# A change to a kernel

A Trainium2 kernel in Tile for eight cores. Each change is traced through the code before it is run; then its result is given, and at the end why.

## The inputs

From the reference program:

~~~python
kernel_name = 'mk_seq_postln_d1_jaxref_r4_80f470'
~~~

The reference program's inputs, by name, type and shape, before any split over the cores:

~~~text
L0_attn_x: bfloat16 [1, 4096, 256]
L0_attn_Wq: bfloat16 [256, 256]
L0_attn_Aq: bfloat16 [256, 8]
L0_attn_Bq: bfloat16 [8, 256]
L0_attn_Wk: bfloat16 [256, 256]
L0_attn_Ak: bfloat16 [256, 8]
L0_attn_Bk: bfloat16 [8, 256]
L0_attn_Wv: bfloat16 [256, 256]
L0_attn_Av: bfloat16 [256, 8]
L0_attn_Bv: bfloat16 [8, 256]
L0_attn_Wp: bfloat16 [256, 256]
L0_ffn_Wg: bfloat16 [256, 8]
L0_ffn_W1: bfloat16 [8, 256, 1024]
L0_ffn_b1: bfloat16 [8, 1024]
L0_ffn_W2: bfloat16 [8, 1024, 256]
L0_ffn_b2: bfloat16 [8, 256]
~~~

## The kernel

This version passes the check below. Lines that stand in the diff are not repeated here, as marked.

~~~python
import numpy as np
import ml_dtypes
import concourse.bass as bass
import concourse.tile as tile
from concourse import mybir
F32 = mybir.dt.float32
BF16 = mybir.dt.bfloat16
U32 = mybir.dt.uint32
# ... lines 9 to 48 stand in the diff
        cst = sb("cst")
        big = sb("big")
        xin = sb("xin", 2)
        wk = sb("wk", 2)
        ppool = sb("ppool", 4)
# ... lines 54 to 102 stand in the diff
            for e in range(0, 8, 2):
# ... lines 104 to 131 stand in the diff
                for ki in range(2):
                    nc.vector.tensor_copy(
                        wT[n][:, ki, :].rearrange("p (s g a d) -> p s g a d", s=2, g=2, a=4),
# ... lines 135 to 158 stand in the diff
                    nc.tensor.matmul(ps[:], lhsT=wT["q"][:, k, s * 128:(s + 1) * 128], rhs=xlT[:, k, :], start=(k == 0), stop=(k == 1))
                for q in range(4):
# ... lines 161 to 187 stand in the diff
                for kt in range(8 * qt):
                    for s in range(2):
                        for a in range(4):
                            if kt < WIN[8 * s + 2 * a + g]:
                                nd[g].append((s, kt, a))
            n = max(len(nd[0]), len(nd[1]))
            for i in range(0, n, 4):
                groups.append((None, [nd[0][i:i + 4], nd[1][i:i + 4]]))
            for s in range(2):
                for r in range(8):
                    kt = 8 * qt + r
# ... lines 199 to 255 stand in the diff
            mv = wk.tile([128, 2], F32, name="mv")
            nc.vector.bn_aggr(out=mv[:], in_=st[:])
            rs = wk.tile([128, 1], F32, name="rs")
            nc.vector.tensor_scalar(out=rs[:], in0=mv[:, 1:2], scalar1=1e-5, scalar2=None, op0=ALU.add)
            nc.gpsimd.tensor_tensor(out=rs[:], in0=rs[:], in1=eps[:], op=ALU.pow)
            nc.vector.tensor_scalar(out=dst, in0=src, scalar1=mv[:, 0:1], scalar2=rs[:], op0=ALU.subtract, op1=ALU.mult)
        srun = ctile([128, 4, 8], BF16, "srun")
        b1T = ctile([128, 64], F32, "b1T")
        st_qt = {}
        def post(qt, O):
            o0 = wk.tile([128, 272], F32, name="o0")
            nc.vector.tensor_copy(o0[:], O[0][:, 0:272])
            o1 = wk.tile([128, 16, 17], F32, name="o1")
            nc.vector.tensor_tensor(out=o1[:].rearrange("p h d -> p (h d)"), in0=o0[:], in1=O[1][:, 0:272], op=ALU.add)
            rl = wk.tile([128, 16], F32, name="rl")
# ... lines 271 to 292 stand in the diff
            lg = wk.tile([128, 8], F32, name="lg")
            nc.vector.tensor_copy(lg[:], ps[:, 0:8])
            v8 = wk.tile([128, 8], F32, name="v8")
            i8 = wk.tile([128, 8], U32, name="i8")
            nc.vector.max(out=v8[:], in_=lg[:])
            nc.vector.max_index(out=i8[:], in_max=v8[:], in_values=lg[:])
            i8f = wk.tile([128, 2], F32, name="i8f")
# ... lines 300 to 306 stand in the diff
            with tc.collective(replica_groups=GROUP, shared_outs=[allh[:]], sems=1) as cc:
                (recv,) = cc.sems
                cc.remote_dma_broadcast_einops(allh[:], ohs[:], remote_sem=recv, repeat="R p f -> S p R f")
                cc.wait_inc(recv, 16, acquire=[allh[:]])
            df = wk.tile([128, 1], F32, name="df")
            nc.vector.tensor_tensor(out=df[:], in0=v8[:, 1:2], in1=v8[:, 0:1], op=ALU.subtract)
            nc.gpsimd.tensor_tensor(out=df[:], in0=econ[:], in1=df[:], op=ALU.pow)
            gt = wk.tile([128, 2], F32, name="gt")
            nc.vector.tensor_scalar(out=gt[:, 0:1], in0=df[:], scalar1=1.0, scalar2=None, op0=ALU.add)
            nc.vector.reciprocal(gt[:, 0:1], gt[:, 0:1])
            nc.vector.tensor_tensor(out=gt[:, 1:2], in0=df[:], in1=gt[:, 0:1], op=ALU.mult)
            wf = wk.tile([128, 8], F32, name="wf")
            nc.vector.tensor_scalar(out=wf[:], in0=oh[:, 0, :], scalar1=gt[:, 0:1], scalar2=None, op0=ALU.mult)
            nc.vector.scalar_tensor_tensor(out=wf[:], in0=oh[:, 1, :], scalar=gt[:, 1:2], in1=wf[:], op0=ALU.mult, op1=ALU.add)
            sq = wk.tile([128, 8], BF16, name="sq")
            with nc.allow_low_precision(reason="counts up to 8 are exact"):
                nc.vector.tensor_reduce(out=sq[:], in_=allh[:].rearrange("p c e -> p e c"), op=ALU.add, axis=AX.X)
            if qt == 0:
                nc.vector.tensor_copy(srun[:, 0], sq[:])
# ... lines 326 to 334 stand in the diff
                nc.tensor.matmul(ps[:, 0:8], lhsT=ones_b, rhs=srun[:, qt - 1], start=False, stop=True)
# ... lines 336 to 349 stand in the diff
            for e in range(8):
                for cb in range(2):
                    ps = pM.tile([128, 512], F32, name="mm")
                    for c in range(4):
                        for k in range(2):
                            hc = (cb * 4 + c) * 128
# ... lines 356 to 368 stand in the diff
            with tc.collective(replica_groups=GROUP, shared_outs=[ob8[:]], sems=1) as cc:
                (recv,) = cc.sems
# ... lines 371 to 388 stand in the diff
~~~

## The check

Each version is built for the chip and then run in the instruction-level simulator with its race detector on. The run must end, and the outputs must be finite and agree with the reference within bounds. A version can fail by a data race, a semaphore race, a deadlock, NaN or inf, wrong values, a read of memory that it has not written, or a refusal by the build. The simulator fills memory that was never written with NaN and refuses most reads of bytes that still belong to an earlier tile. Tile gives a tile its slot at its first write; tiles of one tag take their slots in the order in which the code first writes them, while other ready work may be reordered; a deadlock over slots is found when the kernel is built. The race detector takes semaphore waits and drains, with what follows from them, as order. Queue order serves between TensorE's matmuls and transposes, except in the row-tile case below; on another engine it does not order a compute instruction's write after an earlier compute instruction's read, whatever the distance. It also counts as data races, when nothing orders them, two engines on one PSUM bank and 32-partition quadrant, reads included; two matmuls from different row tiles of one tiling mode into one bank and quadrant; and two Pool instructions in which different Q7 cores both read or both write the same 16 partitions, the cores being counted from each operand's start partition. A wait on an engine's compute instruction covers its earlier compute instructions. Most reads of SBUF or PSUM bytes last written under another tensor's name are refused, padding included.

## Change 1, to the kernel above

~~~diff
--- before.py
+++ after.py
@@ -9,40 +9,71 @@
 ALU = mybir.AluOpType
 ACT = mybir.ActivationFunctionType
 AX = mybir.AxisListType
+ENG = mybir.EngineType
 GROUP = [list(range(8))]
 T, D, H, E, HID = 4096, 256, 16, 8, 1024
 CAP = 1076.0
 SLOPES = [2.0 ** (-0.5 * (i + 1)) for i in range(H)]
-WIN = [min(32, int(np.ceil(100.0 / s / 128.0))) for s in SLOPES]
+WIN = [min(32, int(np.ceil(87.4 / s / 128.0))) for s in SLOPES]
 def input_shard_spec():
     return {}
+class Fill:
+    def __init__(self):
+        self.items, self.now = [], 0
+    def add(self, gen):
+        it = [gen, 0]
+        self.items.append(it)
+        return it
+    def step(self, budget):
+        self.now += 1
+        while budget > 0:
+            it = next((i for i in self.items if i[1] <= self.now), None)
+            if it is None:
+                return
+            budget -= self.pull(it)
+    def pull(self, it):
+        try:
+            r = next(it[0])
+        except StopIteration:
+            self.items.remove(it)
+            return 0
+        if r < 0:
+            it[1] = self.now - r
+            return 0
+        return r
+    def drain(self, it):
+        while it in self.items:
+            self.pull(it)
+    def drain_all(self):
+        while self.items:
+            self.drain(self.items[0])
 def kernel(tc, ins, outs):
     nc = tc.nc
     bf = ml_dtypes.bfloat16
     pid = nc.partition_id()
     x, out = ins["L0_attn_x"], outs[0]
-    ident_np = np.eye(128, dtype=np.float32)
-    c_ident = nc.inline_tensor(ident_np, name="c_ident")
     p = np.arange(128)[:, None]
     t16 = np.arange(16)[None, :]
-    mask_np = np.stack([(8 * t16 + c >= p) for c in range(8)]).astype(bf)
-    c_mask = nc.inline_tensor(np.ascontiguousarray(mask_np), name="c_mask")
+    mc_np = np.zeros((8, 128, 24), np.float32)
+    for c in range(8):
+        mc_np[c, :, :16] = (8 * t16 + c >= p)
+        mc_np[c, :, 16:16 + c] = 1.0
+    c_mc = nc.inline_tensor(mc_np.astype(bf), name="c_mc")
     j = (np.arange(32)[None, :] * 128 + np.arange(128)[:, None]).astype(np.float64)
     w_np = np.exp(-j[:, :, None] * np.array(SLOPES)[None, None, :])
     w_np = np.where(w_np < 1.2e-38, 0.0, w_np).astype(np.float32).reshape(128, 512)
+    cb_np = np.zeros((128, 128 + 264), np.float32)
+    cb_np[:, 0:128] = np.eye(128)
+    cb_np[:, 128:256] = (np.arange(128)[:, None] < np.arange(128)[None, :])
+    cb_np[:, 256:384] = 1.0
+    for a in range(4):
+        cb_np[:, 384 + a] = ((np.arange(128) % 64) // 16 == a)
+    c_b = nc.inline_tensor(cb_np.astype(bf), name="c_b")
     c_w = nc.inline_tensor(w_np.astype(bf), name="c_w")
-    misc_np = np.zeros((128, 128 + 128 + 8 + 8), np.float32)
-    misc_np[:, :128] = (np.arange(128)[:, None] < np.arange(128)[None, :])
-    misc_np[:, 128:256] = 1.0
-    for a in range(4):
-        misc_np[:, 256 + a] = ((np.arange(128) % 64) // 16 == a)
-    c_misc = nc.inline_tensor(misc_np.astype(bf), name="c_misc")
-    cless_np = np.zeros((8, 128, 8), np.float32)
-    for c in range(8):
-        cless_np[c, :, :c] = 1.0
-    c_cless = nc.inline_tensor(cless_np, name="c_cless")
-    iota_np = np.tile(np.arange(8, dtype=np.float32)[None], (128, 1))
-    c_iota = nc.inline_tensor(iota_np, name="c_iota")
+    cf_np = np.zeros((128, 136), np.float32)
+    cf_np[:, 0:128] = np.eye(128)
+    cf_np[:, 128:136] = np.arange(8)[None]
+    c_f = nc.inline_tensor(cf_np, name="c_f")
     from contextlib import ExitStack
     with ExitStack() as es:
         sb = lambda name, bufs=1: es.enter_context(tc.sbuf_pool(name=name, bufs=bufs))
@@ -54,49 +85,59 @@
         pS = es.enter_context(tc.psum_pool(name="pS", bufs=2))
         pO = es.enter_context(tc.psum_pool(name="pO", bufs=1))
         pM = es.enter_context(tc.psum_pool(name="pM", bufs=2))
+        es.enter_context(tc.manual_schedule(engines={ENG.PE, ENG.Activation}))
         def ctile(shape, dt, name):
             return cst.tile(shape, dt, name=name)
-        ident = ctile([128, 128], F32, "ident")
-        nc.sync.dma_start(out=ident[:], in_=c_ident[:, :])
+        cb = ctile([128, 392], BF16, "cb")
+        nc.sync.dma_start(out=cb[:], in_=c_b[:, :])
+        identb, ustrict, ones_b, bdm = cb[:, 0:128], cb[:, 128:256], cb[:, 256:384], cb[:, 384:388]
+        xl = ctile([128, 4, 256], BF16, "xl")
+        xq = x[0].rearrange("(q t c) d -> c t q d", t=128, c=8)
+        xv = x[0].rearrange("(m k p) d -> m p k d", p=128, k=8)
+        xp = [None] * 4
         wnat = {}
-        for i, n in enumerate("qkvp"):
+        for n in "qkvp":
             wnat[n] = ctile([128, 2, 256], BF16, "wn" + n)
-            (nc.sync, nc.scalar)[i % 2].dma_start(
-                out=wnat[n][:], in_=ins["L0_attn_W" + n][:, :].rearrange("(k p) i -> p k i", p=128))
         anat = ctile([128, 2, 3, 8], BF16, "anat")
         bnat = ctile([8, 3, 256], BF16, "bnat")
-        with nc.allow_non_contiguous_dma(reason="small lora factors"):
-            for i, n in enumerate("qkv"):
-                nc.scalar.dma_start(out=anat[:, :, i, :], in_=ins["L0_attn_A" + n][:, :].rearrange("(k p) r -> p k r", p=128))
-                nc.scalar.dma_start(out=bnat[:, i, :], in_=ins["L0_attn_B" + n][:, :])
-        xv = x[0].rearrange("(m k p) d -> m p k d", p=128, k=8)
-        xp = [None] * 4
-        def load_piece(m):
+        def load_w(eng, n):
+            eng.dma_start(out=wnat[n][:], in_=ins["L0_attn_W" + n][:, :].rearrange("(k p) i -> p k i", p=128))
+        def load_ab(eng, i):
+            with nc.allow_non_contiguous_dma(reason="small lora factors"):
+                eng.dma_start(out=anat[:, :, i, :], in_=ins["L0_attn_A" + "qkv"[i]][:, :].rearrange("(k p) r -> p k r", p=128))
+                eng.dma_start(out=bnat[:, i, :], in_=ins["L0_attn_B" + "qkv"[i]][:, :])
+        def load_piece(m, halves=1):
             xp[m] = xin.tile([128, 8, 256], BF16, name="xp")
-            nc.sync.dma_start(out=xp[m][:], in_=xv[m])
-        load_piece(0)
-        xl = ctile([128, 4, 256], BF16, "xl")
-        xq = x[0].rearrange("(q t c) d -> c t q d", t=128, c=8)
+            n = 8 // halves
+            for h in range(halves):
+                nc.sync.dma_start(out=xp[m][:, h * n:(h + 1) * n], in_=xv[m][:, h * n:(h + 1) * n])
+        load_ab(nc.scalar, 1)
+        load_w(nc.scalar, "k")
+        load_ab(nc.gpsimd, 0)
+        xp[0] = xin.tile([128, 8, 256], BF16, name="xp")
+        nc.sync.dma_start(out=xp[0][:, 0:4], in_=xv[0][:, 0:4])
+        load_w(nc.scalar, "q")
         nc.sync.dma_start(out=xl[:], in_=xq[bass.ds(pid, 1)].rearrange("o t q d -> (o t) q d"))
-        mask = ctile([128, 16], BF16, "mask")
-        nc.scalar.dma_start(out=mask[:], in_=c_mask[bass.ds(pid, 1)].rearrange("o p t -> (o p) t"))
+        load_ab(nc.gpsimd, 2)
+        load_w(nc.scalar, "v")
         wtab = ctile([128, 32, 16], BF16, "wtab")
         nc.scalar.dma_start(out=wtab[:], in_=c_w[:, :].rearrange("p (k h) -> p k h", h=16))
-        misc = ctile([128, 272], BF16, "misc")
-        nc.scalar.dma_start(out=misc[:], in_=c_misc[:, :])
-        ustrict, ones_b, bdm = misc[:, 0:128], misc[:, 128:256], misc[:, 256:260]
-        cless = ctile([128, 8], F32, "cless")
-        nc.scalar.dma_start(out=cless[:], in_=c_cless[bass.ds(pid, 1)].rearrange("o p t -> (o p) t"))
-        iota8 = ctile([128, 8], F32, "iota8")
-        nc.scalar.dma_start(out=iota8[:], in_=c_iota[:, :])
+        nc.sync.dma_start(out=xp[0][:, 4:8], in_=xv[0][:, 4:8])
+        mc = ctile([128, 24], BF16, "mc")
+        nc.gpsimd.dma_start(out=mc[:], in_=c_mc[bass.ds(pid, 1)].rearrange("o p t -> (o p) t"))
+        mask, cless = mc[:, 0:16], mc[:, 16:24]
+        load_w(nc.sync, "p")
         load_piece(1)
+        cf = ctile([128, 136], F32, "cf")
+        nc.sync.dma_start(out=cf[:], in_=c_f[:, :])
+        ident, iota8 = cf[:, 0:128], cf[:, 128:136]
         wg = ctile([128, 2, 8], BF16, "wg")
         b1n = ctile([64, 128], BF16, "b1n")
         b2n = ctile([8, 256], BF16, "b2n")
         with nc.allow_non_contiguous_dma(reason="small"):
-            nc.scalar.dma_start(out=wg[:], in_=ins["L0_ffn_Wg"][:, :].rearrange("(k p) e -> p k e", p=128))
-        nc.scalar.dma_start(out=b1n[:], in_=ins["L0_ffn_b1"][:, :].rearrange("e (c p) -> (e c) p", p=128))
-        nc.scalar.dma_start(out=b2n[:], in_=ins["L0_ffn_b2"][:, :])
+            nc.sync.dma_start(out=wg[:], in_=ins["L0_ffn_Wg"][:, :].rearrange("(k p) e -> p k e", p=128))
+        nc.sync.dma_start(out=b1n[:], in_=ins["L0_ffn_b1"][:, :].rearrange("e (c p) -> (e c) p", p=128))
+        nc.sync.dma_start(out=b2n[:], in_=ins["L0_ffn_b2"][:, :])
         w1 = big.tile([128, 8, 2, 1024], BF16, name="w1")
         w2 = big.tile([128, 8, 8, 256], BF16, name="w2")
         def load_ffn():
@@ -104,28 +145,31 @@
                 nc.sync.dma_start(out=w1[:, e:e + 2], in_=ins["L0_ffn_W1"][e:e + 2].rearrange("e (k p) h -> p e k h", p=128))
             for e in range(0, 8, 2):
                 nc.sync.dma_start(out=w2[:, e:e + 2], in_=ins["L0_ffn_W2"][e:e + 2].rearrange("e (c p) d -> p e c d", p=128))
-        identb = ctile([128, 128], BF16, "identb")
-        nc.vector.tensor_copy(identb[:], ident[:])
         wgf = ctile([128, 2, 8], F32, "wgf")
-        nc.vector.tensor_copy(wgf[:], wg[:])
         eps = ctile([128, 1], F32, "eps")
         nc.vector.memset(eps[:], -0.5)
         econ = ctile([128, 1], F32, "econ")
         nc.vector.memset(econ[:], float(np.e))
+        warm = ctile([128, 1], F32, "warm")
+        nc.scalar.activation(out=warm[:], in_=eps[:], func=ACT.Exp)
+        KT = [big.tile([128, 4096], BF16, name="KT%d" % s) for s in range(2)]
+        V = big.tile([128, 32, 16, 17], BF16, name="V")
+        Qbd = [big.tile([128, 4, 4, 128], BF16, name="Qbd%d" % s) for s in range(2)]
+        pdiag = [big.tile([128, 2, 4, 128], BF16, name="pd%d" % i) for i in range(8)]
         aT = ctile([8, 3, 256], BF16, "aT")
-        for i in range(3):
-            ps = pM.tile([128, 512], F32, name="mm")
-            for k in range(2):
-                nc.tensor.matmul(ps[0:8, k * 128:(k + 1) * 128], lhsT=anat[:, k, i, :], rhs=identb[:], start=True, stop=True)
+        wT = {n: ctile([128, 2, 256], BF16, "wT" + n) for n in "qkvp"}
+        def prep_a(i):
+            ps = pM.tile([128, 512], F32, name="mm")
+            for k in range(2):
+                nc.tensor.matmul(ps[0:8, k * 128:(k + 1) * 128], lhsT=anat[:, k, i, :], rhs=identb, start=True, stop=True)
             nc.vector.tensor_scalar(out=aT[:, i, :], in0=ps[0:8, 0:256], scalar1=2.0, scalar2=None, op0=ALU.mult)
-        wT = {}
-        for i, n in enumerate("qkvp"):
-            wT[n] = ctile([128, 2, 256], BF16, "wT" + n)
+        def prep_w(n):
+            i = "qkvp".index(n)
             ps = pM.tile([128, 512], F32, name="mm")
             for ki in range(2):
                 for ko in range(2):
                     o = ps[:, ki * 256 + ko * 128: ki * 256 + (ko + 1) * 128]
-                    nc.tensor.matmul(o, lhsT=wnat[n][:, ko, ki * 128:(ki + 1) * 128], rhs=identb[:], start=True, stop=(n == "p"), skip_group_check=True)
+                    nc.tensor.matmul(o, lhsT=wnat[n][:, ko, ki * 128:(ki + 1) * 128], rhs=identb, start=True, stop=(n == "p"), skip_group_check=True)
                     if n != "p":
                         nc.tensor.matmul(o, lhsT=bnat[:, i, ki * 128:(ki + 1) * 128], rhs=aT[:, i, ko * 128:(ko + 1) * 128], start=False, stop=True, skip_group_check=True)
             if n in "qk":
@@ -135,24 +179,18 @@
                         ps[:, ki * 256:(ki + 1) * 256].rearrange("p (s a g d) -> p s g a d", s=2, g=2, a=4))
             else:
                 nc.vector.tensor_copy(wT[n][:], ps[:].rearrange("p (k o) -> p k o", k=2))
-        KT = [big.tile([128, 4096], BF16, name="KT%d" % s) for s in range(2)]
-        V = big.tile([128, 32, 16, 17], BF16, name="V")
-        Qbd = [big.tile([128, 4, 4, 128], BF16, name="Qbd%d" % s) for s in range(2)]
-        pdiag = [big.tile([128, 2, 4, 128], BF16, name="pd%d" % i) for i in range(8)]
-        for i in range(8):
-            nc.gpsimd.memset(pdiag[i][:], 0.0)
-        nc.gpsimd.tensor_copy(V[:, :, :, 16], wtab[:])
-        def transposes(dst, srcs):
-            for n0 in range(0, len(srcs), 4):
-                for k in range(2):
-                    ps = pM.tile([128, 512], BF16, name="mm")
-                    nn = min(4, len(srcs) - n0)
-                    for n in range(nn):
-                        nc.tensor.transpose(ps[:, n * 128:(n + 1) * 128], srcs[n0 + n][:, k * 128:(k + 1) * 128], identb[:])
-                    nc.vector.tensor_copy(dst[:, k, n0 * 128:(n0 + nn) * 128], ps[:, 0:nn * 128])
+        def tr4(dst, srcs):
+            nn = len(srcs)
+            for k in range(2):
+                ps = pM.tile([128, 512], BF16, name="mm")
+                for n in range(nn):
+                    nc.tensor.transpose(ps[:, n * 128:(n + 1) * 128], srcs[n][:, k * 128:(k + 1) * 128], identb)
+                nc.vector.tensor_copy(dst[:, k, 0:nn * 128], ps[:, 0:nn * 128])
+                yield 270
         def do_q():
             xlT = big.tile([128, 2, 512], BF16, name="xlT")
-            transposes(xlT, [xl[:, q, :] for q in range(4)])
+            yield from tr4(xlT, [xl[:, q, :] for q in range(4)])
+            prep_w("q")
             for s in range(2):
                 ps = pM.tile([128, 512], F32, name="mm")
                 for k in range(2):
@@ -161,27 +199,32 @@
                     nc.vector.tensor_tensor(
                         out=Qbd[s][:, q], in0=ps[:, q * 128:(q + 1) * 128].unsqueeze(1).to_broadcast([128, 4, 128]),
                         in1=bdm.unsqueeze(2).to_broadcast([128, 4, 128]), op=ALU.mult)
-        def project(m):
-            xT = big.tile([128, 2, 1024], BF16, name="xT")
-            transposes(xT, [xp[m][:, k, :] for k in range(8)])
-            for nb in range(2):
-                for s in range(2):
-                    ps = pM.tile([128, 512], F32, name="mm")
+                yield 530
+        def project(m, nb, mid=None):
+            xT = big.tile([128, 2, 512], BF16, name="xT%d" % nb)
+            yield from tr4(xT, [xp[m][:, nb * 4 + k, :] for k in range(4)])
+            if mid:
+                mid()
+            for s in range(2):
+                ps = pM.tile([128, 512], F32, name="mm")
+                for k in range(2):
+                    nc.tensor.matmul(ps[:], lhsT=wT["k"][:, k, s * 128:(s + 1) * 128], rhs=xT[:, k, :], start=(k == 0), stop=(k == 1))
+                nc.vector.tensor_copy(KT[s][:, m * 1024 + nb * 512: m * 1024 + (nb + 1) * 512], ps[:])
+                yield 530
+            for kk in range(0, 4, 2):
+                ps = pM.tile([128, 512], F32, name="mm")
+                for z in range(2):
                     for k in range(2):
-                        nc.tensor.matmul(ps[:], lhsT=wT["k"][:, k, s * 128:(s + 1) * 128], rhs=xT[:, k, nb * 512:(nb + 1) * 512], start=(k == 0), stop=(k == 1))
-                    nc.vector.tensor_copy(KT[s][:, m * 1024 + nb * 512: m * 1024 + (nb + 1) * 512], ps[:])
-                for kk in range(nb * 4, nb * 4 + 4, 2):
-                    ps = pM.tile([128, 512], F32, name="mm")
-                    for z in range(2):
-                        for k in range(2):
-                            nc.tensor.matmul(ps[:, z * 256:(z + 1) * 256], lhsT=xT[:, k, (kk + z) * 128:(kk + z + 1) * 128], rhs=wT["v"][:, k, :], start=(k == 0), stop=(k == 1))
-                    kt = m * 8 + kk
-                    for z in range(2):
-                        nc.vector.tensor_tensor(
-                            out=V[:, kt + z, :, 0:16], in0=ps[:, z * 256:(z + 1) * 256].rearrange("p (h d) -> p h d", h=16),
-                            in1=wtab[:, kt + z, :].unsqueeze(2).to_broadcast([128, 16, 16]), op=ALU.mult)
-        def attention(qt):
-            O = [pO.tile([128, 512], F32, name="O%d" % u) for u in range(2)]
+                        nc.tensor.matmul(ps[:, z * 256:(z + 1) * 256], lhsT=xT[:, k, (kk + z) * 128:(kk + z + 1) * 128], rhs=wT["v"][:, k, :], start=(k == 0), stop=(k == 1))
+                kt = m * 8 + nb * 4 + kk
+                for z in range(2):
+                    nc.vector.tensor_tensor(
+                        out=V[:, kt + z, :, 0:16], in0=ps[:, z * 256:(z + 1) * 256].rearrange("p (h d) -> p h d", h=16),
+                        in1=wtab[:, kt + z, :].unsqueeze(2).to_broadcast([128, 16, 16]), op=ALU.mult)
+                yield 530
+        fill = Fill()
+        proj = {}
+        def attention_groups(qt):
             groups = []
             nd = [[], []]
             for g in range(2):
@@ -199,57 +242,64 @@
                     a0 = [a for a in range(4) if kt < WIN[8 * s + 2 * a + 1]]
                     if a0:
                         groups.append((r, [[(s, kt, a) for a in a0], [(s, kt, a) for a in a0]]))
-            started = [False, False]
             total = sum(len(b) for _, bl in groups for b in bl)
-            done = 0
-            def av(r, bl, P):
-                nonlocal done
+            st = {"started": [False, False], "done": 0, "total": total, "O": None, "qt": qt}
+            return [(st, r, bl, i == len(groups) - 1) for i, (r, bl) in enumerate(groups)]
+        def do_qk(st, r, bl, last):
+            qt = st["qt"]
+            for b in bl:
+                for (s, kt, a) in b:
+                    f = proj.get(kt // 4)
+                    if f is not None and f in fill.items:
+                        fill.drain(f)
+            S = pS.tile([128, 2, 512], F32, name="S")
+            wd = 128 if r is None else 128 - 16 * r
+            c0 = 128 - wd
+            i = [0, 0]
+            while i[0] < len(bl[0]) or i[1] < len(bl[1]):
                 for g in range(2):
-                    for i, (s, kt, a) in enumerate(bl[g]):
-                        h = 8 * s + 2 * a + g
-                        done += 1
-                        for u in range(2):
-                            nc.tensor.matmul(O[u][:, h * 17:(h + 1) * 17], lhsT=P[64 * u:64 * u + 64, g, i, :], rhs=V[64 * u:64 * u + 64, kt, h, :],
-                                             start=not started[u], stop=(done == total), skip_group_check=True)
-                            started[u] = True
-            pend = None
-            di = 0
-            for r, bl in groups:
-                S = pS.tile([128, 2, 512], F32, name="S")
-                wd = 128 if r is None else 128 - 16 * r
-                c0 = 128 - wd
+                    if i[g] >= len(bl[g]):
+                        continue
+                    s, kt, a = bl[g][i[g]]
+                    e = i[g] + 1
+                    while e < len(bl[g]) and bl[g][e][:2] == (s, kt) and bl[g][e][2] == bl[g][e - 1][2] + 1:
+                        e += 1
+                    nc.tensor.matmul(S[:, g, i[g] * wd:e * wd].rearrange("p (n w) -> p n w", w=wd),
+                                     lhsT=KT[s][64 * g:64 * g + 64, kt * 128:(kt + 1) * 128],
+                                     rhs=Qbd[s][64 * g:64 * g + 64, qt, a:a + e - i[g], c0:128], start=True, stop=True, skip_group_check=True)
+                    i[g] = e
+            return S
+        def do_exp(S, st, r, bl, last):
+            wd = 128 if r is None else 128 - 16 * r
+            c0 = 128 - wd
+            if r is None:
+                P = ppool.tile([128, 2, 4, 128], BF16, name="P")
+            else:
+                P = pdiag[r]
+            lens = [len(b) for b in bl]
+            if lens[0] == lens[1]:
+                nb = lens[0]
+                nc.scalar.activation(out=P[:, :, 0:nb, c0:128], in_=S[:, :, 0:nb * wd].rearrange("p g (n w) -> p g n w", w=wd), func=ACT.Exp, scale=0.25)
+            else:
                 for g in range(2):
-                    i = 0
-                    while i < len(bl[g]):
-                        s, kt, a = bl[g][i]
-                        e = i + 1
-                        while e < len(bl[g]) and bl[g][e][:2] == (s, kt) and bl[g][e][2] == bl[g][e - 1][2] + 1:
-                            e += 1
-                        nc.tensor.matmul(S[:, g, i * wd:e * wd].rearrange("p (n w) -> p n w", w=wd),
-                                         lhsT=KT[s][64 * g:64 * g + 64, kt * 128:(kt + 1) * 128],
-                                         rhs=Qbd[s][64 * g:64 * g + 64, qt, a:a + e - i, c0:128], start=True, stop=True, skip_group_check=True)
-                        i = e
-                if r is None:
-                    P = ppool.tile([128, 2, 4, 128], BF16, name="P")
-                else:
-                    P = pdiag[r]
-                lens = [len(b) for b in bl]
-                if lens[0] == lens[1]:
-                    nb = lens[0]
-                    nc.scalar.activation(out=P[:, :, 0:nb, c0:128], in_=S[:, :, 0:nb * wd].rearrange("p g (n w) -> p g n w", w=wd), func=ACT.Exp, scale=0.25)
-                else:
-                    for g in range(2):
-                        if lens[g]:
-                            nc.scalar.activation(out=P[:, g, 0:lens[g], c0:128], in_=S[:, g, 0:lens[g] * wd].rearrange("p (n w) -> p n w", w=wd), func=ACT.Exp, scale=0.25)
-                if r is not None:
-                    nb = lens[0]
-                    dg = P[:, :, 0:nb, c0:c0 + 16]
-                    nc.gpsimd.tensor_tensor(out=dg, in0=dg, in1=mask[:].unsqueeze(1).unsqueeze(1).to_broadcast([128, 2, nb, 16]), op=ALU.mult)
-                if pend is not None:
-                    av(*pend)
-                pend = (r, bl, P)
-            av(*pend)
-            return O
+                    if lens[g]:
+                        nc.scalar.activation(out=P[:, g, 0:lens[g], c0:128], in_=S[:, g, 0:lens[g] * wd].rearrange("p (n w) -> p n w", w=wd), func=ACT.Exp, scale=0.25)
+            if r is not None:
+                nb = lens[0]
+                dg = P[:, :, 0:nb, c0:c0 + 16]
+                nc.gpsimd.tensor_tensor(out=dg, in0=dg, in1=mask.unsqueeze(1).unsqueeze(1).to_broadcast([128, 2, nb, 16]), op=ALU.mult)
+            return P
+        def do_av(P, st, r, bl, last):
+            if st["O"] is None:
+                st["O"] = [pO.tile([128, 512], F32, name="O%d" % u) for u in range(2)]
+            for g in range(2):
+                for i, (s, kt, a) in enumerate(bl[g]):
+                    h = 8 * s + 2 * a + g
+                    st["done"] += 1
+                    for u in range(2):
+                        nc.tensor.matmul(st["O"][u][:, h * 17:(h + 1) * 17], lhsT=P[64 * u:64 * u + 64, g, i, :], rhs=V[64 * u:64 * u + 64, kt, h, :],
+                                         start=not st["started"][u], stop=(st["done"] == st["total"]), skip_group_check=True)
+                        st["started"][u] = True
         def layernorm(src, dst):
             st = wk.tile([128, 6], F32, name="st")
             nc.vector.bn_stats(out=st[:], in_=src)
@@ -271,22 +321,28 @@
             nc.vector.reciprocal(rl[:], o1[:, :, 16])
             on = wk.tile([128, 16, 16], BF16, name="on")
             nc.vector.tensor_tensor(out=on[:], in0=o1[:, :, 0:16], in1=rl[:].unsqueeze(2).to_broadcast([128, 16, 16]), op=ALU.mult)
+            yield -3
             oT = wk.tile([128, 2, 128], BF16, name="oT")
-            transposes(oT, [on[:].rearrange("p h d -> p (h d)")])
+            yield from tr4(oT, [on[:].rearrange("p h d -> p (h d)")])
+            yield -1
             ps = pM.tile([128, 512], F32, name="mm")
             for k in range(2):
                 nc.tensor.matmul(ps[:, 0:256], lhsT=oT[:, k, :], rhs=wT["p"][:, k, :], start=(k == 0), stop=(k == 1))
+            yield 270
             r1 = wk.tile([128, 256], F32, name="r1")
             nc.vector.tensor_tensor(out=r1[:], in0=ps[:, 0:256], in1=xl[:, qt, :], op=ALU.add)
             x1 = wk.tile([128, 256], F32, name="x1")
             layernorm(r1[:], x1[:])
-            ps = pM.tile([128, 512], F32, name="mm")
-            for k in range(2):
-                nc.tensor.transpose(ps[:, k * 128:(k + 1) * 128], x1[:, k * 128:(k + 1) * 128], ident[:])
+            yield -5
+            ps = pM.tile([128, 512], F32, name="mm")
+            for k in range(2):
+                nc.tensor.transpose(ps[:, k * 128:(k + 1) * 128], x1[:, k * 128:(k + 1) * 128], ident)
             x1Tf = wk.tile([128, 2, 128], F32, name="x1Tf")
             x1T = wk.tile([128, 2, 128], BF16, name="x1T")
             nc.vector.tensor_copy(x1Tf[:], ps[:, 0:256].rearrange("p (k t) -> p k t", k=2))
             nc.vector.tensor_copy(x1T[:], x1Tf[:])
+            yield 600
+            yield -2
             ps = pM.tile([128, 512], F32, name="mm")
             for k in range(2):
                 nc.tensor.matmul(ps[:, 0:8], lhsT=x1Tf[:, k, :], rhs=wgf[:, k, :], start=(k == 0), stop=(k == 1))
@@ -300,7 +356,7 @@
             nc.vector.tensor_copy(i8f[:], i8[:, 0:2])
             oh = wk.tile([128, 2, 8], F32, name="oh")
             for k in range(2):
-                nc.vector.tensor_scalar(out=oh[:, k, :], in0=iota8[:], scalar1=i8f[:, k:k + 1], scalar2=None, op0=ALU.is_equal)
+                nc.vector.tensor_scalar(out=oh[:, k, :], in0=iota8, scalar1=i8f[:, k:k + 1], scalar2=None, op0=ALU.is_equal)
             ohs = wk.tile([128, 8], BF16, name="ohs")
             nc.vector.tensor_tensor(out=ohs[:], in0=oh[:, 0, :], in1=oh[:, 1, :], op=ALU.add)
             allh = wk.tile([128, 8, 8], BF16, name="allh")
@@ -326,9 +382,11 @@
             elif qt < 3:
                 nc.vector.tensor_tensor(out=srun[:, qt], in0=srun[:, qt - 1], in1=sq[:], op=ALU.add)
             cm = wk.tile([128, 8, 8], F32, name="cm")
-            nc.vector.tensor_tensor(out=cm[:], in0=allh[:], in1=cless[:].unsqueeze(2).to_broadcast([128, 8, 8]), op=ALU.mult)
+            nc.vector.tensor_tensor(out=cm[:], in0=allh[:], in1=cless.unsqueeze(2).to_broadcast([128, 8, 8]), op=ALU.mult)
             own = wk.tile([128, 8], F32, name="own")
             nc.vector.tensor_reduce(out=own[:], in_=cm[:].rearrange("p c e -> p e c"), op=ALU.add, axis=AX.X)
+            yield 200
+            yield -9
             ps = pM.tile([128, 512], F32, name="mm")
             nc.tensor.matmul(ps[:, 0:8], lhsT=ustrict, rhs=sq[:], start=True, stop=(qt == 0))
             if qt:
@@ -336,14 +394,18 @@
             nc.vector.tensor_tensor(out=own[:], in0=ps[:, 0:8], in1=own[:], op=ALU.add)
             nc.vector.scalar_tensor_tensor(out=wf[:], in0=own[:], scalar=CAP, in1=wf[:], op0=ALU.is_lt, op1=ALU.mult)
             st_qt[qt] = (x1, x1T, wf)
+            yield 60
+            yield -2
         def moe(qt):
             x1, x1T, wf = st_qt[qt]
             ps = pM.tile([128, 512], F32, name="mm")
-            nc.tensor.transpose(ps[0:8, 0:128], wf[:], ident[:])
+            nc.tensor.transpose(ps[0:8, 0:128], wf[:], ident)
+            yield 100
             wfT = wk.tile([8, 128], BF16, name="wfT")
             nc.vector.tensor_copy(wfT[:], ps[0:8, 0:128])
             ps = pM.tile([128, 512], F32, name="mm")
             nc.tensor.matmul(ps[:, 0:256], lhsT=wfT[:], rhs=b2n[:], start=True, stop=True)
+            yield 140
             acc = wk.tile([128, 256], F32, name="acc")
             nc.vector.tensor_tensor(out=acc[:], in0=ps[:, 0:256], in1=x1[:], op=ALU.add)
             hp = big.tile([128, 8, 8, 128], BF16, name="hp")
@@ -356,13 +418,17 @@
                             nc.tensor.matmul(ps[:, c * 128:(c + 1) * 128], lhsT=w1[:, e, k, hc:hc + 128], rhs=x1T[:, k, :], start=(k == 0), stop=(k == 1))
                     nc.vector.tensor_tensor(out=hp[:, e, cb * 4:cb * 4 + 4, :], in0=ps[:].rearrange("p (c t) -> p c t", c=4),
                                             in1=b1T[:, e * 8 + cb * 4: e * 8 + cb * 4 + 4].unsqueeze(2).to_broadcast([128, 4, 128]), op=ALU.add)
+                    yield 540
+            yield -2
             for e in range(0, 8, 2):
                 nc.scalar.activation(out=hp[:, e:e + 2], in_=hp[:, e:e + 2], func=ACT.Gelu_apprx_tanh)
+            yield -3
             for e in range(8):
                 ps = pM.tile([128, 512], F32, name="mm")
                 for c in range(8):
                     nc.tensor.matmul(ps[:, 0:256], lhsT=hp[:, e, c, :], rhs=w2[:, e, c, :], start=(c == 0), stop=(c == 7))
                 nc.vector.scalar_tensor_tensor(out=acc[:], in0=ps[:, 0:256], scalar=wf[:, e:e + 1], in1=acc[:], op0=ALU.mult, op1=ALU.add)
+                yield 1050
             ob = wk.tile([128, 256], BF16, name="ob")
             layernorm(acc[:], ob[:])
             ob8 = wk.tile([128, 8, 256], BF16, name="ob8")
@@ -371,18 +437,52 @@
                 cc.remote_dma_broadcast_einops(ob8[:], ob[:], remote_sem=recv, repeat="R p f -> S p R f")
                 cc.wait_inc(recv, 16, acquire=[ob8[:]])
             nc.sync.dma_start(out=out[0].rearrange("(q t c) d -> q t c d", t=128, c=8)[qt], in_=ob8[:])
-        do_q()
-        project(0)
+        prep_a(1)
+        prep_w("k")
+        prep_a(0)
+        for _ in project(0, 0, lambda: None):
+            pass
+        prep_a(2)
+        prep_w("v")
+        for _ in do_q():
+            pass
+        for i in range(8):
+            nc.gpsimd.memset(pdiag[i][:], 0.0)
+        nc.gpsimd.tensor_copy(V[:, :, :, 16], wtab[:])
+        proj[1] = fill.add(project(0, 1))
+        def late_prep():
+            nc.vector.tensor_copy(wgf[:], wg[:])
+            prep_w("p")
+            ps = pM.tile([128, 512], F32, name="mm")
+            nc.tensor.matmul(ps[:, 0:64], lhsT=b1n[:], rhs=cb[0:64, 0:64], start=True, stop=True)
+            nc.vector.tensor_copy(b1T[:], ps[:, 0:64])
+            yield 600
         load_piece(2)
         load_ffn()
-        ps = pM.tile([128, 512], F32, name="mm")
-        nc.tensor.matmul(ps[:, 0:64], lhsT=b1n[:], rhs=identb[0:64, 0:64], start=True, stop=True)
-        nc.vector.tensor_copy(b1T[:], ps[:, 0:64])
-        for qt in range(4):
-            O = attention(qt)
-            if qt < 3:
-                project(qt + 1)
-                if qt == 0:
+        fill.add(late_prep())
+        def chain(*gens):
+            for g in gens:
+                yield from g
+        for nb in range(2):
+            proj[2 + nb] = fill.add(project(1, nb))
+        def boundary(st):
+            qt = st["qt"]
+            if qt + 2 < 4:
+                if qt + 2 == 3:
                     load_piece(3)
-            post(qt, O)
-            moe(qt)
+                for nb in range(2):
+                    proj[2 * (qt + 2) + nb] = fill.add(project(qt + 2, nb))
+            fill.add(chain(post(qt, st["O"]), moe(qt)))
+        G = [g for qt in range(4) for g in attention_groups(qt)]
+        S = {}
+        for i in range(2):
+            S[i] = do_qk(*G[i])
+        for i in range(len(G)):
+            P = do_exp(S.pop(i), *G[i])
+            if i + 2 < len(G):
+                S[i + 2] = do_qk(*G[i + 2])
+            do_av(P, *G[i])
+            if G[i][3]:
+                boundary(G[i][0])
+            fill.step(400)
+        fill.drain_all()
~~~

### Trace

1. Hunks, in order.
 - Constants: `WIN` uses 87.4; a class `Fill` is added; constants are packed into `c_mc`, `c_b`, `c_w`, `c_f`.
 - Loads: `manual_schedule` for PE and Activation; tiles `cb`, `mc`, `cf` replace `ident`, `mask`, `misc`, `cless`, `iota8`, `identb`; DMA order and queues change; `xp[0]` is loaded in halves.
 - Preparation: weight loops become `prep_a(i)` and `prep_w(n)`, writing `aT` and `wT` through PSUM tag `mm`.
 - `tr4`, `do_q` and `project(m, nb, mid=None)` become generators; `xT` splits into `xT0` and `xT1`.
 - Attention splits into `do_qk`, `do_exp`, `do_av` with tags `S` (2 slots of 2 banks), `P` (4), `O0` and `O1` (1 each).
 - `post` and `moe` gain yields.
 - The driver is rewritten: preparation order, fill items, a two-group lookahead, `boundary`.

2. Window constant. Weights below 1.2e-38 are zeroed, so a key counts only while j·s < about 87.3. With 87.4, WIN becomes 1, 2, 2, 3, 4, 6, 8, 11, 16, 22, 31, then 32. Every nonzero entry stays inside ceil(87.4/s/128) tiles. The extra even-head blocks in the diagonal groups meet zero rows of V. No term is lost.

3. Packed constants. `cb` has 392 columns: identity 0–127, strict upper 128–255, ones 256–383, `bdm` 384–387. The array is 128+264 = 392 wide, so the slices fit. `mc` is 16+8 = 24 wide and `cf` is 128+8 = 136. `cless` is now bf16 holding 0 and 1, which are exact. Each view is of a tile filled by one DMA, so the names and bytes agree.

4. PSUM total: `S` 2×2 banks, `O0`+`O1` 2, `mm` 2, which is 8 of 8. The row tiles g=0 and g=1 write `S[:, 0]` and `S[:, 1]`, separate banks. The row tiles u=0 and u=1 write `O0` and `O1`. Different row tiles therefore never share a bank.

5. Driver, first trips, by who writes `aT` and `wT`.
 - `prep_a(1)` writes `aT[:, 1, :]`.
 - `prep_w("k")` reads `aT[:, 1]` and writes `wT["k"]`.
 - `prep_a(0)` writes `aT[:, 0, :]`.
 - `for _ in project(0, 0, lambda: None): pass` runs the whole generator at once.
 - Only then come `prep_a(2)` and `prep_w("v")`.

6. Inside `project(0, 0, ...)`. `tr4` transposes four slices of `xp[0][:, 0:4]`, loaded by the first half DMA, into `xT0`. `if mid: mid()` calls a lambda that returns None and writes nothing. Two trips over s read `wT["k"]`, which is written, and fill `KT[s][:, 0:512]`. Then kk=0 and kk=2 run:
 `nc.tensor.matmul(ps[:, z * 256:(z + 1) * 256], lhsT=xT[:, k, ...], rhs=wT["v"][:, k, :], ...)`.
 That is eight matmuls reading `wT["v"]`.

7. Question: has anything written `wT["v"]` by then? The dictionary line `wT = {n: ctile([128, 2, 256], BF16, "wT" + n) for n in "qkvp"}` only names the tiles. The only writes to `wT[n]` are the two `tensor_copy` forms in `prep_w(n)`, and the V one is `nc.vector.tensor_copy(wT[n][:], ps[:]...)`. `prep_w("v")` is called once, after the loop over `project(0, 0)` is exhausted. In the earlier code all four weights were prepared in a loop before any `project`. So the read precedes the only write in the code.

8. Could scheduling turn it round? PE is under `manual_schedule`, so its instructions presumably keep code order. The matmuls of `prep_w("v")` come after those eight on PE, and the copy filling `wT["v"]` depends on them. Even without that setting, the tracked relation is write-after-read, so the copy has to wait for the readers. No order puts the write first. The read finds a tile with no content, and no slot either, since the slot comes with the first write.

9. What would follow from the values: V tiles 0 to 3 would be NaN, and every later query attends to them. The read itself comes earlier than any output.

10. Other preparation. `prep_a(0)` precedes `prep_w("q")` inside `do_q`. `late_prep` writes `wT["p"]`, `b1T` and `wgf` as the second fill item. Step i=0 spends 270+270 on `project(0, 1)`, i=1 spends 530, and the `do_qk` for r=4 at i=2 drains the rest. `late_prep` runs in the same step, far ahead of `post`. These close.

11. `load_piece(2)` reuses the slot of `xp[0]` before `project(0, 1)` has read it in code order. The release waits for all accessors, and those transposes need nothing from the later DMAs on the sync queue. No cycle forms.

12. `O` with one slot. Groups per qt are 16, 24, 30 and 37. At i=16 the first `do_av` of qt=1 needs the bank that `post(0)` reads, while `post(0)` starts only around i=25, after two projections. Its `o0` and `o1` depend only on the old `O` and on free `wk` slots, so VectorE can run them first. A late overlap of three chains on two `x1` slots was not followed to the end.

13. Weighing. The read of `wT["v"]` in `project(0, 0)` before its only write is certain on every schedule and is met within the first matmuls. NaN in outputs would only be its consequence. A slot cycle in the tail is merely possible. The forecast is a failure by a read of unwritten memory.

Verdict before the run: it reads memory that it has not written, or goes out of bounds (chance of passing: 3 in 100).

### Result

The version read memory that it had not written, or went out of bounds.

~~~text
concourse.bass_interp.WorkerFailure: Worker process crashed during simulation: 1 (exit code 1), 2 (exit code 1), 3 (exit code 1), 4 (exit code 1), 5 (exit code 1), 6 (exit code 1), 7 (exit code 1), 8 (exit code 1)
Worker 1 raised RuntimeError: Attempt to read data for sbuf tensor wTv_189 (id: 44) accessed memory that's uninitialized
(The other workers' errors are in this exception's `raised`, and on stderr.)
~~~

## Trying a fix

Steps 5 to 7 found it: `wTv_189` is `wT["v"]`, read by the kk matmuls of `project(0, 0, ...)` before `prep_w("v")`, its only writer. The hook `mid` got an empty lambda. It should carry the V preparation, after `tr4` and before those matmuls.

~~~diff
--- before.py
+++ after.py
@@ -441,8 +441,6 @@
         prep_w("k")
         prep_a(0)
-        for _ in project(0, 0, lambda: None):
+        for _ in project(0, 0, lambda: (prep_a(2), prep_w("v"))):
             pass
-        prep_a(2)
-        prep_w("v")
         for _ in do_q():
             pass
~~~

`mid()` now writes `aT[:, 2]` and then `wT["v"]` before the first read, from `anat`, `bnat` and `wnat["v"]`, whose loads stand earlier. The two `mm` tiles are each copied out at once, so two slots suffice and no space is added. What remains is a fault that the early stop hid, or a cycle over `O0`, `hp` or `x1T` when the chains of `post` and `moe` overlap. The order of the fill items makes that unlikely. Chance of passing: 86 in 100.

The patched version passed the check.

The run confirms that the printed order supplies `wT["v"]` in time and that nothing hidden behind the first fault fails this check; it was not run on a chip. The patch cures the fault by putting the writer ahead of its readers, which now wait for it. It gives up the later place of the V preparation, which now stands ahead of the K trips of `project(0, 0, ...)`. No other printed read of `wT` precedes its `prep_w`, so no other place needs mending.

## Why change 1 failed

The rule that decides the case is the check's own: memory must be written before it is read. Dependencies follow code order, so a writer that stands after its readers has to wait for them and cannot be moved ahead.

Before the change, one loop over all four weights stood ahead of `do_q()` and `project(0)`, so every `wT` tile was full before its first reader.

On a chip the result would be wrong (not run): V tiles 0 to 3 would be computed from whatever bytes SBUF held.

The trace in hindsight. The forecast before the first run was right. Steps 6 to 8 decided it: the empty `mid()`, the eight V matmuls and the single later `prep_w("v")` hold on a recount. The words "no slot either" in step 8 are not borne out: the failing version was built, and the message complains only of content that was never written. Step 1 wrongly counts `c_w` among the newly packed constants; the diff leaves that line as it was. Also recounted: `post(0)` beginning at i=25, and eight PSUM banks.

Step 8's "presumably keep code order" was a guess about `manual_schedule`, but the write-after-read argument carries it without that.

A deadlock over slots is found when the kernel is built, so the build of the failing version already speaks against the slot cycles weighed in steps 11 and 12. Its run stopped too early to test more. The patched version keeps `load_piece(2)`, the one-slot `O` tiles and `boundary` as they were and passes, so neither the `xp` reuse, the `O` hand-over nor the unfinished `x1` doubt is a fault under this check.

To carry over. When a straight preparation loop is split into helpers and generators that are interleaved by hand, list for each tile that the loop filled the calls that write it, and check that they precede every stage of a generator that reads it, including the last stages of one run to exhaustion.
